# A change to a kernel

A Trainium2 kernel in raw Bass. Each change is traced through the code before it is run; then its result is given, and at the end why.

## The inputs

From the reference program:

~~~python
kernel_name = 'mk_adj_preln_d2_adj_r2_8fb99b'
~~~

The reference program's inputs, by name, type and shape:

~~~text
x: float32 [2048, 256]
adj: float32 [2048, 2048]
L0_gnn_W_sa: float32 [256, 256]
L0_gnn_a_sa: float32 [1, 512]
L0_gnn_W_gcnb: float32 [256, 256]
L0_gnn_b_gcnb: float32 [256]
L0_gnn_Wa: float32 [1, 512]
L0_gnn_ba: float32 [1]
L0_gnn_Wb: float32 [1, 512]
L0_gnn_bb: float32 [1]
L1_gnn_weight: float32 [256, 256]
L1_gnn_bias: float32 [256]
L1_gnn_node_w: float32 [256, 1]
L1_gnn_edge_w: float32 [256, 256]
~~~

## The kernel

This version passes the check below. Parts that the changes do not touch are left out, as marked.

~~~python
import concourse.bass as bass
from concourse import mybir
from contextlib import ExitStack
def build_two_graph_blocks(nc: bass.Bass, x, adj, adj_t, W_sa, a_sa, W_gcnb, b_gcnb, Wa, ba, Wb, bb,
                           weight, bias, node_w, edge_w, out):
    f32, f32r = mybir.dt.float32, mybir.dt.float32r
    ALU = mybir.AluOpType
    ACT = mybir.ActivationFunctionType
    AX = mybir.AxisListType
    RED = bass.bass_isa.ReduceOp
    P = 128
    N, D = x.shape
    KD = D // P
    NT = N // P
    GT = 4
    GN = GT * P
    NG = N // GN
    PAIRS = NT // 2
    EW = 4
    ER = 4
    ZR = 3
    DX = D + 2
    DE = D + 4
    GCN_AFTER = [2, 4, 6, 7]
    SLOPE = 0.01
    NEG_BIG = 9.0e15
    F32_MAX = 3.0e38
    EPS_LN, EPS_ATT = 1e-5, 1e-5
    ctx = ExitStack()
    with ctx:
        def sb(name, shape, dt=f32, on=ctx):
            return on.enter_context(nc.sbuf_tensor(name, shape, dt))
        def sem(name):
            return ctx.enter_context(nc.semaphore(name))
        x_sb = sb("x_sb", [P, NT, D])
        z_sb = sb("z_sb", [P, ZR, GT, D])
        stage_hi = sb("stage_hi", [P, 2, KD, GN], f32r)
        stage_lo = sb("stage_lo", [P, 2, KD, GN], f32r)
        ident = sb("ident", [P, P])
        stats = sb("stats", [P, NT, 6])
        mean_var = sb("mean_var", [P, NT, 2])
# ... lines 42 to 78 left out
        hh_hi = sb("hh_hi", [P, KD, N], f32r)
        hh_lo = sb("hh_lo", [P, KD, N], f32r)
        s_hl = sb("s_hl", [P, NT, 2, D], f32r)
        w1_hi = sb("w1_hi", [P, KD, 2 * D + 2], f32r)
        w1_lo = sb("w1_lo", [P, KD, 2 * D + 2], f32r)
        mask = sb("mask", [P, 2, N])
        em = sb("em", [P, 2, N])
        pt_hi = sb("pt_hi", [P, 2, NT, P], f32r)
        pt_lo = sb("pt_lo", [P, 2, NT, P], f32r)
        hs_hi = sb("hs_hi", [P, 2, KD, P], f32r)
        hs_lo = sb("hs_lo", [P, 2, KD, P], f32r)
        row_max2 = sb("row_max2", [P, 2, 2])
        neg_max = sb("neg_max", [P, 2])
        row_sum = sb("row_sum", [P, 2])
        row_rsum = sb("row_rsum", [P, 2])
        row_flag = sb("row_flag", [P, 2])
        row_coef = sb("row_coef", [P, 2])
        o_part = sb("o_part", [P, 2, D])
        o_sb = sb("o_sb", [P, 2, D])
# ... lines 98 to 105 left out
        node_att = sb("node_att", [P, NT])
        ps = ctx.enter_context(nc.psum_tensor("ps", [P, 8, GN], f32))
# ... lines 108 to 137 left out
        h1_done, h1_hi, h1_lo = sem("h1_done"), sem("h1_hi"), sem("h1_lo")
# ... lines 139 to 141 left out
            sem("natt_ready"))
        mask_loaded = [sem("mask_loaded0"), sem("mask_loaded1")]
        mask_ready = sem("mask_ready")
        hs_ready = sem("hs_ready")
        e_done = sem("e_done")
        em_ready = sem("em_ready")
        nmax_ready, p_ready = sem("nmax_ready"), sem("p_ready")
        t_done = sem("t_done")
        pthi_ready, ptlo_ready = sem("pthi_ready"), sem("ptlo_ready")
        o_done, op_ready, o_ready = sem("o_done"), sem("op_ready"), sem("o_ready")
        rr_ready, rf_ready, rc_ready = sem("rr_ready"), sem("rf_ready"), sem("rc_ready")
        out_stored = [sem("out_stored0"), sem("out_stored1")]
        xg = x.rearrange("(g t p) d -> g p t d", t=GT, p=P)
        adjt_v = adj_t.rearrange("(q t p) n -> q p t n", q=4, p=P)
        adj_v = adj.rearrange("(t p) n -> t p n", p=P)
        out_v = out.rearrange("(t p) d -> t p d", p=P)
        def z_rows(n):
            if n < NG + 2:
                return z_sb[:, n % ZR, :, :]
            return em[:, n % 2, 0:GT * D].rearrange("p (t d) -> p t d", t=GT)
        def kview(w):
            return w.rearrange("(k p) c -> p k c", p=P)
        def three_products(pe_out, lhs_hi, lhs_lo, rhs_hi, rhs_lo):
            terms = [(lhs_hi, rhs_hi), (lhs_hi, rhs_lo), (lhs_lo, rhs_hi)]
            for n, (a, b) in enumerate(terms):
                for k in range(KD):
                    last = nc.tensor.matmul(pe_out, a(k), b(k), start=(n == 0 and k == 0),
                                            stop=(n == 2 and k == KD - 1))
            return last
        block = ctx.enter_context(nc.Block())
        @block.sync
        def _(sp):
            for g in range(NG):
                sp.dma_start(x_sb[:, g * GT:(g + 1) * GT, :], xg[g]).then_inc(x_loaded[g], 16)
                if g == 0:
                    sp.dma_start(w0_raw[:, :, 0, 0:D], kview(W_sa)).then_inc(w0_loaded, 16)
                    sp.dma_start(a_bc[:, :], a_sa[0].partition_broadcast(P)).then_inc(w0_loaded, 16)
                    sp.dma_start(w0_raw[:, :, 1, 0:D], kview(W_gcnb)).then_inc(w0_loaded, 16)
            sp.dma_start(bgc_bc[:, :], b_gcnb.partition_broadcast(P)).then_inc(vec_loaded, 16)
            sp.dma_start(bias_bc[:, :], bias.partition_broadcast(P)).then_inc(vec_loaded, 16)
            sp.dma_start(gate_bias[:, 0:1], ba.partition_broadcast(P)).then_inc(vec_loaded, 16)
            sp.dma_start(gate_bias[:, 1:2], bb.partition_broadcast(P)).then_inc(vec_loaded, 16)
            sp.dma_start(w1_raw[:, :, 0:D], kview(edge_w)).then_inc(w1_loaded, 16)
            sp.dma_start(w1_raw[:, :, D:2 * D], kview(weight)).then_inc(w1_loaded, 16)
            sp.dma_start(w1_raw[:, :, 2 * D:2 * D + 1], kview(node_w),
                         allow_slow_non_contiguous=True).then_inc(w1_loaded, 16)
            sp.wait_ge(e_used, ER + NG * PAIRS)
            sp.wait_ge(x1_kept, NG)
            for t in range(2):
                sp.dma_start(mask[:, t, :], adj_v[t]).then_inc(mask_loaded[t], 16)
            with sp.Fori(0, NT // 2 - 1) as i:
                for s in range(2):
                    sp.wait_ge(em_ready, i * 4 + 2 * s + 2)
                    sp.dma_start(mask[:, s, :], adj_v[i * 2 + s + 2]).then_inc(mask_loaded[s], 16)
                for s in range(2):
                    sp.wait_ge(o_ready, i * 2 + s + 1)
                    sp.dma_start(out_v[i * 2 + s], o_sb[:, s, :]).then_inc(out_stored[s], 16)
            for s in range(2):
                sp.wait_ge(o_ready, NT - 1 + s)
                sp.dma_start(out_v[NT - 2 + s], o_sb[:, s, :]).then_inc(out_stored[s], 16)
            for s in range(2):
                sp.wait_ge(out_stored[s], 16 * (NT // 2))
        @block.gpsimd
        def _(pool):
            def load_adj_quarter(b, q):
                pool.dma_start(adj_ring[:, q * 4:(q + 1) * 4, :],
                               adjt_v[q][:, :, bass.ds(b * GN, GN)]).then_inc(adj_loaded[q], 16)
            nc.gpsimd.memset(ident[:, :], 0.0).then_inc(ident_z, 1)
            nc.gpsimd.memset(minus_half[:, :], -0.5)
            nc.gpsimd.memset(w0_raw[:, :, 0, D:DX], 0.0)
            nc.gpsimd.memset(w0_raw[:, :, 0, DX + 1:DE], 0.0)
            nc.gpsimd.memset(w1_raw[:, :, 2 * D + 1:2 * D + 2], 0.0)
            pool.wait_ge(ident_z, 1)
            nc.gpsimd.affine_select(out=ident[:, :], in_=ident[:, :], compare_op=ALU.not_equal, fill=1.0, base=0,
                                    pattern=[[-1, P]], channel_multiplier=1).then_inc(consts_ready, 1)
            def group_rstd(n):
                g = n % NG
                sl = slice(g * GT, (g + 1) * GT)
                pool.wait_ge(mv_ready, GT * (n + 1))
                if n >= NG:
                    pool.wait_ge(z_ready, g + 1)
                nc.gpsimd.tensor_scalar(rstd[:, sl], mean_var[:, sl, 1], EPS_LN, None, ALU.add).then_inc(ve_ready, 1)
                pool.wait_ge(ve_ready, n + 1)
                nc.gpsimd.tensor_tensor(rstd[:, sl], rstd[:, sl], minus_half[:, sl], ALU.pow
                                        ).then_inc(rstd_ready, 1)
            for g in range(NG):
                group_rstd(g)
                load_adj_quarter(0, g)
            with pool.Fori(1, NG) as b:
                for q in range(4):
                    pool.wait_ge(adj_pe, b * 4 + (q + 1 - 4))
                    pool.wait_ge(ew_m, b * PAIRS + (2 * q + 2 - PAIRS))
                    load_adj_quarter(b, q)
            for g in range(NG):
                group_rstd(NG + g)
            pool.wait_ge(vec_loaded, 64)
            nc.gpsimd.tensor_scalar(bias_bc[:, :], bias_bc[:, :], 0.5, None, ALU.add).then_inc(xbias_ready, 1)
            pool.wait_ge(xbias_ready, 1)
            for g in range(NG):
                xs = x_sb[:, g * GT:(g + 1) * GT, :]
                pool.wait_ge(z_ready, NG + g + 1)
                if g == NG - 1:
                    pool.wait_ge(x1_kept, NG)
                nc.gpsimd.tensor_tensor(xs, xs, bias_bc[:, :].unsqueeze(1).broadcast_to([P, GT, D]), ALU.add
                                        ).then_inc(xbias_ready, 1)
            def stage_row(i, s):
                nc.gpsimd.tensor_copy(hs_hi[:, s, :, :], hh_hi[:, :, bass.ds(i * P, P)].bitcast(f32))
                nc.gpsimd.tensor_copy(hs_lo[:, s, :, :], hh_lo[:, :, bass.ds(i * P, P)].bitcast(f32)
                                      ).then_inc(hs_ready, 1)
            pool.wait_ge(h1_hi, 2 * NG)
            pool.wait_ge(h1_lo, 2 * NG)
            stage_row(2, 0)
            stage_row(3, 1)
            pool.wait_ge(vmax_s, 1)
            nc.gpsimd.partition_all_reduce(v_gmax[:, :], v_max[:, :], P, RED.max).then_inc(vgmax_s, 1)
            pool.wait_ge(vexp_s, 1)
            nc.gpsimd.partition_all_reduce(v_gsum[:, :], v_sum[:, :], P, RED.add).then_inc(vgsum_s, 1)
            with pool.Fori(2, NT // 2) as i:
                for s in range(2):
                    pool.wait_ge(e_done, i * 4 + (2 * s + 2 - 4))
                    stage_row(i * 2 + s, s)
        @block.scalar
        def _(act):
            def relu_stage(n):
                act.wait_ge(tr_done, n + 1)
                if 2 <= n < NG + 2:
                    act.wait_ge(g_done, GT * min(n - 1, NG))
                if n >= NG + 2:
                    act.wait_ge(s1_done, GT * (n - NG - 1))
                tb = 0 if n < NG else 4
                nc.scalar.activation(stage_hi[:, n % 2, :, :], ps[:, tb:tb + 2, :], ACT.Relu).then_inc(sthi_ready, 1)
            for side in range(2):
                for c, w in enumerate((Wa, Wb)):
                    col = D + 2 * side + c
                    act.dma_start(w0_raw[:, :, 1, col:col + 1],
                                  w[0:1, side * D:(side + 1) * D].rearrange("o (k p) -> p k o", p=P),
                                  allow_slow_non_contiguous=True).then_inc(cols_loaded, 16)
            act.wait_ge(consts_ready, 1)
            act.wait_ge(cols_loaded, 4 * 16)
            act.wait_ge(w0_loaded, 3 * 16)
            act.wait_ge(u_ready, 2 * KD)
            nc.scalar.copy(ul_hi[:, :, :], u_left[:, :].unsqueeze(2).broadcast_to([P, KD, P]))
            nc.scalar.copy(w0_hi[:, :, :, :], w0_raw[:, :, :, :]).then_inc(wsplit_hi, 1)
            relu_stage(0)
            for g in range(NG):
                act.wait_ge(sl_done, g + 1)
                nc.scalar.copy(sl_bc[:, g * GN:(g + 1) * GN], ps[:, 6 + g % 2, :]).then_inc(sl_ready, 1)
                for t in range(GT):
                    if t == 2 and g + 1 < NG:
# ... lines 291 to 293 left out
                    b0 = 2 + 2 * (j % 2)
                    nc.scalar.copy(ab_hi[:, j, :, :], ps[:, b0:b0 + 2, 0:DE]).then_inc(g_hi, 1)
            def score_sum(b, p):
                if p >= PAIRS:
                    b, p = b + 1, p - PAIRS
                for h in range(2):
                    last = nc.scalar.activation(ew[:, p % EW, h, :], sl_bc[:, bass.ds(b * GN, GN)], ACT.Identity,
                                                bias=s_right[:, 2 * p + h:2 * p + h + 1])
                last.then_inc(ew_s, 1)
            def score_exp(b, p):
                act.wait_ge(ew_z, b * PAIRS + p + 1)
                w = ew[:, p % EW, :, :]
                nc.scalar.activation(w, w, ACT.Exp, scale=-1.0).then_inc(ew_x, 1)
            def score_hi(b, p):
                act.wait_ge(ew_m, b * PAIRS + p + 1)
                act.wait_ge(e_used, b * PAIRS + p + 1)
                nc.scalar.copy(e_hi[:, p % ER, :, :], ew[:, p % EW, :, :]).then_inc(ehi_ready, 1)
            def score_block(b, first, last):
                for p in range(PAIRS):
                    if not last or p + 2 < PAIRS:
# ... lines 314 to 330 left out
            def attention_part(b, y):
                act.wait_ge(coef_ready, b + 1)
                for t in range(GT):
                    last = nc.scalar.activation(y[:, t, :], ps[:, t, 0:D], ACT.Copy, scale=coef_a[:, t:t + 1])
                last.then_inc(xa_free, 1)
            def y_tanh(b, y):
                act.wait_ge(y_ready, b + 1)
                nc.scalar.activation(y, y, ACT.Tanh, scale=0.5).then_inc(yt_ready, 1)
            def keep_x1(b, y):
                act.wait_ge(x1_ready, b + 1)
                nc.scalar.copy(x_sb[:, bass.ds(b * GT, GT), :], y).then_inc(x1_kept, 1)
            act.wait_ge(sr_ready, 1)
            act.wait_ge(sl_ready, NG)
# ... lines 344 to 351 left out
            act.wait_ge(w1_loaded, 48)
            nc.scalar.copy(w1_hi[:, :, :], w1_raw[:, :, :]).then_inc(w1_hi_s, 1)
            act.wait_ge(tr_done, NG + 1)
            attention_part(NG - 1, y_end)
            for g in range(NG):
                for m in range(KD):
                    n = g * KD + m
                    act.wait_ge(h1_done, n + 1)
                    nc.scalar.copy(hh_hi[:, m, g * GN:(g + 1) * GN], ps[:, 6 + m, :]).then_inc(h1_hi, 1)
                if g < NG - 1:
                    relu_stage(NG + g + 1)
                if g == 0:
                    y_tanh(NG - 1, y_end)
                for t in range(GT):
                    j = g * GT + t
                    act.wait_ge(s1_done, j + 1)
                    nc.scalar.copy(s_hl[:, j, 0, :], ps[:, t, 0:D]).then_inc(s1_hi, 1)
                if g == 0:
                    keep_x1(NG - 1, y_end)
            def make_mask(s, n):
                act.wait_ge(mask_loaded[s], n)
                nc.scalar.activation(mask[:, s, :], mask[:, s, :], ACT.Copy, bias=-NEG_BIG, scale=NEG_BIG
                                     ).then_inc(mask_ready, 1)
            def exp_row(i, s):
                act.wait_ge(nmax_ready, i + 1)
                nc.scalar.activation(em[:, s, :], em[:, s, :], ACT.Exp, bias=neg_max[:, s:s + 1],
                                     accum_out=row_sum[:, s:s + 1]).then_inc(p_ready, 1)
            def transposed_hi(i, s, q):
                act.wait_ge(t_done, i * 4 + q + 1)
                nc.scalar.copy(pt_hi[:, s, 4 * q:4 * q + 4, :],
                               ps[:, 4 + q % 2, :].rearrange("p (t c) -> p t c", t=4)).then_inc(pthi_ready, 1)
            make_mask(0, 16)
            make_mask(1, 16)
            exp_row(0, 0)
            act.wait_ge(vneg_s, 1)
            nc.scalar.activation(v_exp[:, :], v_sb[:, :], ACT.Exp, bias=v_ngmax[:, 0:1],
                                 accum_out=v_sum[:, :]).then_inc(vexp_s, 1)
            with act.Fori(0, NT // 2 - 1) as i:
                for s in range(2):
                    for q in range(4):
                        transposed_hi(i * 2 + s, s, q)
                    make_mask(s, i * 16 + 32)
                    exp_row(i * 2 + s + 1, 1 - s)
            for s in range(2):
                for q in range(4):
                    transposed_hi(NT - 2 + s, s, q)
                if s == 0:
                    exp_row(NT - 1, 1)
        @block.vector
        def _(dve):
            dve.sem_inc(elo_ready, EW)
# ... lines 403 to 405 left out
            def group_stats(g):
                dve.wait_ge(x_loaded[g], 16)
                for j in range(g * GT, (g + 1) * GT):
                    nc.vector.bn_stats(stats[:, j, :], x_sb[:, j, :]).then_inc(stats_d, 1)
                for j in range(g * GT, (g + 1) * GT):
                    dve.wait_ge(stats_d, j + 1)
                    nc.vector.bn_aggr(mean_var[:, j, :], stats[:, j, :]).then_inc(mv_ready, 1)
            def normalise(n):
# ... lines 414 to 416 left out
                if ZR <= n < NG + 2:
                    dve.wait_ge(tr_done, n - ZR + 1)
                for t in range(GT):
                    j = g * GT + t
# ... lines 421 to 423 left out
            def relu_stage_lo(n):
                dve.wait_ge(sthi_ready, n + 1)
                tb = 0 if n < NG else 4
                nc.vector.scalar_tensor_tensor(out=stage_lo[:, n % 2, :, :], in0=ps[:, tb:tb + 2, :], scalar=0.0,
                                               in1=stage_hi[:, n % 2, :, :].bitcast(f32), op0=ALU.max,
                                               op1=ALU.subtract).then_inc(stlo_ready, 1)
            def score_weights():
                dve.wait_ge(w0_loaded, 3 * 16)
                for k in range(KD):
                    for side, dst in enumerate((u_left[:, k:k + 1], w0_raw[:, k, 0, DX:DX + 1])):
                        nc.vector.tensor_tensor_reduce(out=u_junk[:, 2 * k + side, :], in0=w0_raw[:, k, 0, 0:D],
                                                       in1=a_bc[:, side * D:(side + 1) * D], scale=1.0, scalar=0.0,
                                                       op0=ALU.mult, op1=ALU.add, accum_out=dst).then_inc(u_ready, 1)
            def split_weights_lo():
                dve.wait_ge(u_ready, 2 * KD)
                ul_b = u_left[:, :].unsqueeze(2).broadcast_to([P, KD, P])
                dve.wait_ge(wsplit_hi, 1)
                nc.vector.tensor_tensor(ul_lo[:, :, :], ul_b, ul_hi[:, :, :].bitcast(f32), ALU.subtract)
                nc.vector.tensor_tensor(w0_lo[:, :, :, :], w0_raw[:, :, :, :], w0_hi[:, :, :, :].bitcast(f32),
                                        ALU.subtract).then_inc(wsplit, 1)
            group_stats(0)
            score_weights()
# ... lines 446 to 451 left out
            for g in range(NG):
                for t in range(GT):
# ... lines 454 to 458 left out
                    nc.vector.tensor_tensor(ab_lo[:, j, :, :], ps[:, b0:b0 + 2, 0:DE],
                                            ab_hi[:, j, :, :].bitcast(f32), ALU.subtract).then_inc(g_lo, 1)
                    if t == 2 and g + 2 < NG:
                        normalise(g + 2)
# ... lines 463 to 476 left out
            def leaky_relu(b, p):
                if p >= PAIRS:
                    b, p = b + 1, p - PAIRS
                dve.wait_ge(ew_s, b * PAIRS + p + 1)
                w = ew[:, p % EW, :, :]
                nc.vector.scalar_tensor_tensor(out=w, in0=w, scalar=SLOPE, in1=w, op0=ALU.mult, op1=ALU.max
                                               ).then_inc(ew_z, 1)
            def mask_pair(b, p):
                if p >= PAIRS:
                    b, p = b + 1, p - PAIRS
                if p % 2 == 0:
                    dve.wait_ge(adj_loaded[p // 2], b * 16 + 16)
                dve.wait_ge(ew_x, b * PAIRS + p + 1)
                w = ew[:, p % EW, :, :]
                nc.vector.scalar_tensor_tensor(out=w, in0=w, scalar=F32_MAX,
                                               in1=adj_ring[:, 2 * p:2 * p + 2, :].bitcast(f32), op0=ALU.min,
                                               op1=ALU.mult).then_inc(ew_m, 1)
            def score_lo(b, p):
                dve.wait_ge(ehi_ready, b * PAIRS + p + 1)
                nc.vector.tensor_tensor(e_lo[:, p % ER, :, :], ew[:, p % EW, :, :],
                                        e_hi[:, p % ER, :, :].bitcast(f32), ALU.subtract).then_inc(elo_ready, 1)
            def read_gcn(b):
                dve.wait_ge(adj_pe, b * 4 + 4)
                nc.vector.tensor_tensor(gate_z[:, :, :], ps[:, 4:8, D:DX], gate_x[:, bass.ds(b * GT, GT), :], ALU.add
                                        ).then_inc(gz_ready, 1)
                nc.vector.tensor_tensor(yb, ps[:, 4:8, 0:D], bgc_bc[:, :].unsqueeze(1).broadcast_to([P, GT, D]),
                                        ALU.add).then_inc(xb_free, 1)
            def make_gates(b):
                dve.wait_ge(gt_ready, b + 1)
                nc.vector.tensor_scalar(gate[:, :, :], gate_t[:, :, :], 0.5, 0.5, ALU.mult, ALU.add
                                        ).then_inc(gate_ready, 1)
            def attention_coefs(b):
                dve.wait_ge(e_used, b * PAIRS + (ER + PAIRS))
                dve.wait_ge(gate_ready, b + 1)
                nc.vector.tensor_scalar(e_sum[:, :], ps[:, 0:4, D], EPS_ATT, None, ALU.add).then_inc(esum_ready, 1)
                dve.wait_ge(esum_ready, b + 1)
                nc.vector.reciprocal(e_rsum[:, :], e_sum[:, :]).then_inc(ersum_ready, 1)
                dve.wait_ge(ersum_ready, b + 1)
                nc.vector.tensor_tensor(coef_a[:, :], e_rsum[:, :], gate[:, :, 0], ALU.mult).then_inc(coef_ready, 1)
            def make_y(b, y):
                dve.wait_ge(xa_free, b + 2)
                for t in range(GT):
                    last = nc.vector.scalar_tensor_tensor(out=y[:, t, :], in0=yb[:, t, :], scalar=gate[:, t, 1:2],
                                                          in1=y[:, t, :], op0=ALU.mult, op1=ALU.add)
                last.then_inc(y_ready, 1)
            def update_x(b, y):
                dve.wait_ge(yt_ready, b + 1)
                nc.vector.scalar_tensor_tensor(out=y, in0=y, scalar=0.5, in1=x_sb[:, bass.ds(b * GT, GT), :],
                                               op0=ALU.mult, op1=ALU.add).then_inc(x1_ready, 1)
# ... lines 526 to 574 left out
            for g in range(NG):
                for m in range(KD):
                    n = g * KD + m
                    if m == KD - 1 and g < NG - 1:
                        relu_stage_lo(NG + g + 1)
                    dve.wait_ge(h1_hi, n + 1)
                    nc.vector.tensor_tensor(hh_lo[:, m, g * GN:(g + 1) * GN], ps[:, 6 + m, :],
                                            hh_hi[:, m, g * GN:(g + 1) * GN].bitcast(f32), ALU.subtract
                                            ).then_inc(h1_lo, 1)
                if g == 0:
                    update_x(NG - 1, y_end)
# ... lines 586 to 588 left out
                for t in range(GT):
# ... lines 590 to 592 left out
                    nc.vector.tensor_tensor(s_hl[:, j, 1, :], ps[:, t, 0:D], s_hl[:, j, 0, :].bitcast(f32),
                                            ALU.subtract).then_inc(s1_lo, 1)
            dve.wait_ge(s1_lo, NT)
            nc.vector.tensor_reduce(v_max[:, :], v_sb[:, :], AX.X, ALU.max).then_inc(vmax_s, 1)
            def masked_half(i, s, h):
                dve.wait_ge(e_done, i * 2 + h + 1)
                dve.wait_ge(mask_ready, i + 1)
                if not (isinstance(i, int) and i == 0 and h == 0):
                    dve.wait_ge(em_ready, i * 2 + h)
                nc.vector.memset(wait_cell[:, :], 0.0)
                nc.vector.tensor_tensor_reduce(
                    out=em[:, s, h * 1024:(h + 1) * 1024], in0=ps[:, 2 * h:2 * h + 2, :],
                    in1=mask[:, s, h * 1024:(h + 1) * 1024].rearrange("p (a b) -> p a b", a=2),
                    scale=1.0, scalar=-3.0e38, op0=ALU.add, op1=ALU.max,
                    accum_out=row_max2[:, s, h:h + 1]).then_inc(em_ready, 1)
            def row_maximum(i, s):
                dve.wait_ge(em_ready, i * 2 + 2)
                nc.vector.tensor_reduce(neg_max[:, s:s + 1], row_max2[:, s, :], AX.X, ALU.max, negate=True
                                        ).then_inc(nmax_ready, 1)
            def transposed_lo(i, s, q):
                dve.wait_ge(pthi_ready, i * 4 + q + 1)
                nc.vector.tensor_tensor(pt_lo[:, s, 4 * q:4 * q + 4, :],
                                        ps[:, 4 + q % 2, :].rearrange("p (t c) -> p t c", t=4),
                                        pt_hi[:, s, 4 * q:4 * q + 4, :].bitcast(f32), ALU.subtract
                                        ).then_inc(ptlo_ready, 1)
            def finish_row(i, s, stored):
                dve.wait_ge(p_ready, i + 1)
                nc.vector.reciprocal(row_rsum[:, s:s + 1], row_sum[:, s:s + 1]).then_inc(rr_ready, 1)
                nc.vector.tensor_scalar(row_flag[:, s:s + 1], neg_max[:, s:s + 1], 0.5 * NEG_BIG,
                                        node_att[:, bass.ds(i, 1)], ALU.is_lt, ALU.mult).then_inc(rf_ready, 1)
                dve.wait_ge(rr_ready, i + 1)
                dve.wait_ge(rf_ready, i + 1)
                nc.vector.tensor_tensor(row_coef[:, s:s + 1], row_rsum[:, s:s + 1], row_flag[:, s:s + 1], ALU.mult
                                        ).then_inc(rc_ready, 1)
                dve.wait_ge(rc_ready, i + 1)
                dve.wait_ge(o_done, i + 1)
                if stored is not None:
                    dve.wait_ge(out_stored[s], stored)
                nc.vector.scalar_tensor_tensor(out=o_part[:, s, :], in0=ps[:, 6 + s, D:2 * D],
                                               scalar=row_coef[:, s:s + 1], in1=x_sb[:, bass.ds(i, 1), :].squeeze(1),
                                               op0=ALU.mult, op1=ALU.add).then_inc(op_ready, 1)
                dve.wait_ge(op_ready, i + 1)
                nc.vector.scalar_tensor_tensor(out=o_sb[:, s, :], in0=ps[:, 6 + s, 0:D],
                                               scalar=row_coef[:, s:s + 1], in1=o_part[:, s, :],
                                               op0=ALU.mult, op1=ALU.add).then_inc(o_ready, 1)
            def node_attention():
                dve.wait_ge(vgsum_s, 1)
                nc.vector.reciprocal(v_rsum[:, :], v_gsum[:, :]).then_inc(vr_s, 1)
                dve.wait_ge(vr_s, 1)
                nc.vector.tensor_scalar(node_att[:, :], v_exp[:, :], v_rsum[:, 0:1], None, ALU.mult
                                        ).then_inc(natt_ready, 1)
                dve.wait_ge(natt_ready, 1)
                dve.wait_ge(xbias_ready, NG + 1)
            def row_pair_step(i, s, stored):
                masked_half(i + 1, 1 - s, 0)
                transposed_lo(i, s, 0)
                transposed_lo(i, s, 1)
                masked_half(i + 1, 1 - s, 1)
                row_maximum(i + 1, 1 - s)
                transposed_lo(i, s, 2)
                transposed_lo(i, s, 3)
                if isinstance(i, int) and i == 0:
                    node_attention()
                finish_row(i, s, stored)
            masked_half(0, 0, 0)
            masked_half(0, 0, 1)
            row_maximum(0, 0)
            dve.wait_ge(vgmax_s, 1)
            nc.vector.tensor_scalar(v_ngmax[:, :], v_gmax[:, :], -1.0, None, ALU.mult).then_inc(vneg_s, 1)
            row_pair_step(0, 0, None)
            row_pair_step(1, 1, None)
            with dve.Fori(1, NT // 2 - 1) as i:
                for s in range(2):
                    row_pair_step(i * 2 + s, s, i * 16)
            row_pair_step(NT - 2, 0, 16 * (NT // 2 - 1))
            for q in range(4):
                transposed_lo(NT - 1, 1, q)
            finish_row(NT - 1, 1, 16 * (NT // 2 - 1))
        @block.tensor
        def _(pe):
            def transpose_group(n):
                tb = 0 if n < NG else 4
                pe.wait_ge(z_ready, n + 1)
                if n == 0:
                    pe.wait_ge(consts_ready, 1)
                if n == NG:
                    pe.wait_ge(xb_free, NG + 1)
                if n >= 1:
                    pe.wait_ge(sthi_ready, n)
                    pe.wait_ge(stlo_ready, n)
                for t in range(GT):
                    for k in range(KD):
                        last = nc.tensor.transpose(ps[:, tb + k, t * P:(t + 1) * P],
                                                   z_rows(n)[:, t, k * P:(k + 1) * P], ident[:, :])
                last.then_inc(tr_done, 1)
            def stage(part, n, cols):
                return lambda k: part[:, n % 2, k, cols]
            transpose_group(0)
            for g in range(NG):
# ... lines 692 to 698 left out
                three_products(ps[:, 6 + g % 2, :], lambda k: ul_hi[:, k, :], lambda k: ul_lo[:, k, :],
                               stage(stage_hi, g, every), stage(stage_lo, g, every)).then_inc(sl_done, 1)
                for t in range(GT):
                    if t == 2 and g + 1 < NG:
# ... lines 703 to 754 left out
            for g in range(NG):
# ... lines 756 to 759 left out
                for m in range(KD):
                    if g >= 1:
                        pe.wait_ge(h1_lo, (g - 1) * KD + m + 1)
                    rows = slice(m * P, (m + 1) * P)
                    three_products(ps[:, 6 + m, :], lambda k: w1_hi[:, k, rows], lambda k: w1_lo[:, k, rows],
                                   stage(stage_hi, n, every), stage(stage_lo, n, every)).then_inc(h1_done, 1)
                if g < NG - 1:
                    transpose_group(n + 1)
                for t in range(GT):
# ... lines 769 to 773 left out
                    wide = slice(D, 2 * D + 2)
                    three_products(ps[:, t, 0:DX], stage(stage_hi, n, cols), stage(stage_lo, n, cols),
                                   lambda k: w1_hi[:, k, wide], lambda k: w1_lo[:, k, wide]).then_inc(s1_done, 1)
            def score_half(i, s, h):
                if isinstance(i, int) and i < 2:
                    rows = slice(i * P, (i + 1) * P)
                    lhs_hi, lhs_lo = (lambda k: hh_hi[:, k, rows]), (lambda k: hh_lo[:, k, rows])
                else:
                    lhs_hi, lhs_lo = (lambda k: hs_hi[:, s, k, :]), (lambda k: hs_lo[:, s, k, :])
                if isinstance(i, int) and i == 0:
                    pe.wait_ge(s1_lo, NT - 2 + 2 * h)
                else:
                    pe.wait_ge(em_ready, i * 2 + (h - 1))
                for c in range(2 * h, 2 * h + 2):
                    cols = slice(c * GN, (c + 1) * GN)
                    last = three_products(ps[:, c, :], lhs_hi, lhs_lo, lambda k: hh_hi[:, k, cols],
                                          lambda k: hh_lo[:, k, cols])
                last.then_inc(e_done, 1)
            def transpose_quarter(i, s, q, first):
                if q >= 2 or not first:
                    pe.wait_ge(ptlo_ready, i * 4 + (q - 1))
                for t in range(4):
                    last = nc.tensor.transpose(ps[:, 4 + q % 2, t * P:(t + 1) * P],
                                               em[:, s, (4 * q + t) * P:(4 * q + t + 1) * P], ident[:, :])
                last.then_inc(t_done, 1)
            def row_products(i, s, first):
                if not first:
                    pe.wait_ge(o_ready, i - 1)
                for q in range(4):
                    pe.wait_ge(ptlo_ready, i * 4 + q + 1)
                    for j in range(4 * q, 4 * q + 4):
                        def hi_product():
                            return nc.tensor.matmul(ps[:, 6 + s, :], pt_hi[:, s, j, :], s_hl[:, j, :, :],
                                                    start=(j == 0), stop=(j == NT - 1))
                        if j == 0:
                            hi_product()
                        last = nc.tensor.matmul(ps[:, 6 + s, 0:D], pt_lo[:, s, j, :], s_hl[:, j, 0, :], start=False,
                                                stop=False)
                        if j > 0:
                            last = hi_product()
                last.then_inc(o_done, 1)
            def row_step(i, s, first, first_o):
                if not (isinstance(i, int) and i == 0):
                    pe.wait_ge(hs_ready, i)
                score_half(i + 1, 1 - s, 0)
                pe.wait_ge(p_ready, i + 1)
                transpose_quarter(i, s, 0, first)
                transpose_quarter(i, s, 1, first)
                score_half(i + 1, 1 - s, 1)
                transpose_quarter(i, s, 2, first)
                transpose_quarter(i, s, 3, first)
                row_products(i, s, first_o)
            pe.wait_ge(h1_lo, KD * NG)
            score_half(0, 0, 0)
            score_half(0, 0, 1)
            row_step(0, 0, True, True)
            row_step(1, 1, False, True)
            with pe.Fori(1, NT // 2 - 1) as i:
                for s in range(2):
                    row_step(i * 2 + s, s, False, False)
            row_step(NT - 2, 0, False, False)
            pe.wait_ge(p_ready, NT)
            for q in range(4):
                transpose_quarter(NT - 1, 1, q, False)
            row_products(NT - 1, 1, False)
_INS = ["x", "adj", "adj_t", "L0_gnn_W_sa", "L0_gnn_a_sa", "L0_gnn_W_gcnb", "L0_gnn_b_gcnb", "L0_gnn_Wa", "L0_gnn_ba",
        "L0_gnn_Wb", "L0_gnn_bb", "L1_gnn_weight", "L1_gnn_bias", "L1_gnn_node_w", "L1_gnn_edge_w"]
def kernel(**inputs):
    import numpy as _np
    import concourse.bacc as _bacc
    from concourse import mybir as _mybir
    from concourse.bass_utils import run_bass_kernel_spmd as _run
    nc = _bacc.Bacc("TRN2", target_bir_lowering=False, num_devices=1)
    arrays, args = {}, []
    for name in _INS:
        a = _np.asarray(inputs["adj"]).T if name == "adj_t" else inputs[name]
        a = _np.ascontiguousarray(a)
        arrays[f"in_{name}_dram"] = a
        args.append(nc.dram_tensor(f"in_{name}_dram", a.shape, _mybir.dt.from_np(a.dtype), kind="ExternalInput").ap())
    x = arrays["in_x_dram"]
    args.append(nc.dram_tensor("out_0_dram", x.shape, _mybir.dt.from_np(x.dtype), kind="ExternalOutput").ap())
    build_two_graph_blocks(nc, *args)
    r = _run(nc, [arrays], core_ids=[0])
    return r.results[0]["out_0_dram"]
~~~

## The check

Each version is built for the chip and then run in the instruction-level simulator with its race detector on. The run must end, and the outputs must be finite and agree with the reference within bounds. A version can fail by a data race, a semaphore race, a deadlock, NaN or inf, wrong values, a read of memory that it has not written, or a refusal by the build. The simulator fills memory that was never written with NaN and refuses most reads of bytes that still belong to an earlier tile.

## Change 1, to the kernel above

~~~diff
--- before.py
+++ after.py
@@ -22,6 +22,8 @@
     DX = D + 2
     DE = D + 4
     GCN_AFTER = [2, 4, 6, 7]
+    HALF = NT // 2
+    KEPT_A = 56
     SLOPE = 0.01
     NEG_BIG = 9.0e15
     F32_MAX = 3.0e38
@@ -33,9 +35,12 @@
         def sem(name):
             return ctx.enter_context(nc.semaphore(name))
         x_sb = sb("x_sb", [P, NT, D])
-        z_sb = sb("z_sb", [P, ZR, GT, D])
-        stage_hi = sb("stage_hi", [P, 2, KD, GN], f32r)
-        stage_lo = sb("stage_lo", [P, 2, KD, GN], f32r)
+        early = ExitStack()
+        with early:
+            z_sb = sb("z_sb", [P, ZR, GT, D], f32, early)
+            stage_hi = sb("stage_hi", [P, 2, KD, GN], f32r, early)
+            stage_lo = sb("stage_lo", [P, 2, KD, GN], f32r, early)
+        kept_a = sb("kept_a", [P, KEPT_A, P])
         ident = sb("ident", [P, P])
         stats = sb("stats", [P, NT, 6])
         mean_var = sb("mean_var", [P, NT, 2])
@@ -83,10 +88,9 @@
         w1_lo = sb("w1_lo", [P, KD, 2 * D + 2], f32r)
         mask = sb("mask", [P, 2, N])
         em = sb("em", [P, 2, N])
-        pt_hi = sb("pt_hi", [P, 2, NT, P], f32r)
-        pt_lo = sb("pt_lo", [P, 2, NT, P], f32r)
-        hs_hi = sb("hs_hi", [P, 2, KD, P], f32r)
-        hs_lo = sb("hs_lo", [P, 2, KD, P], f32r)
+        pt_hi = sb("pt_hi", [P, NT, P], f32r)
+        pt_lo = sb("pt_lo", [P, NT, P], f32r)
+        kept_b = sb("kept_b", [P, 11 + 10 + 9 + 8, P])
         row_max2 = sb("row_max2", [P, 2, 2])
         neg_max = sb("neg_max", [P, 2])
         row_sum = sb("row_sum", [P, 2])
@@ -142,7 +146,7 @@
             sem("natt_ready"))
         mask_loaded = [sem("mask_loaded0"), sem("mask_loaded1")]
         mask_ready = sem("mask_ready")
-        hs_ready = sem("hs_ready")
+        kept_ready = sem("kept_ready")
         e_done = sem("e_done")
         em_ready = sem("em_ready")
         nmax_ready, p_ready = sem("nmax_ready"), sem("p_ready")
@@ -159,6 +163,18 @@
             if n < NG + 2:
                 return z_sb[:, n % ZR, :, :]
             return em[:, n % 2, 0:GT * D].rearrange("p (t d) -> p t d", t=GT)
+        def kept_strip(i, k0, k1):
+            r = i % HALF
+            at = sum(NT - 1 - n for n in range(r if r < 4 else 4))
+            if r >= 4:
+                at = sum(NT - 1 - n for n in range(4, r))
+            home = kept_a if r < 4 else kept_b
+            return home[:, at + k0 - i - 1:at + k1 - i - 1, :]
+        def kept_span(i, h):
+            return max(i + 1, h * HALF), (h + 1) * HALF
+        def kept_count(i, h):
+            spans = [(n, g) for n in range(i + 1) for g in range(2) if (n, g) <= (i, h)]
+            return sum(k0 < k1 for k0, k1 in (kept_span(n, g) for n, g in spans))
         def kview(w):
             return w.rearrange("(k p) c -> p k c", p=P)
         def three_products(pe_out, lhs_hi, lhs_lo, rhs_hi, rhs_lo):
@@ -189,16 +205,13 @@
             sp.wait_ge(x1_kept, NG)
             for t in range(2):
                 sp.dma_start(mask[:, t, :], adj_v[t]).then_inc(mask_loaded[t], 16)
-            with sp.Fori(0, NT // 2 - 1) as i:
-                for s in range(2):
-                    sp.wait_ge(em_ready, i * 4 + 2 * s + 2)
-                    sp.dma_start(mask[:, s, :], adj_v[i * 2 + s + 2]).then_inc(mask_loaded[s], 16)
-                for s in range(2):
-                    sp.wait_ge(o_ready, i * 2 + s + 1)
-                    sp.dma_start(out_v[i * 2 + s], o_sb[:, s, :]).then_inc(out_stored[s], 16)
-            for s in range(2):
-                sp.wait_ge(o_ready, NT - 1 + s)
-                sp.dma_start(out_v[NT - 2 + s], o_sb[:, s, :]).then_inc(out_stored[s], 16)
+            for i in range(NT + 1):
+                if i + 2 < NT:
+                    sp.wait_ge(em_ready, 2 * i + 2)
+                    sp.dma_start(mask[:, i % 2, :], adj_v[i + 2]).then_inc(mask_loaded[i % 2], 16)
+                if i >= 1:
+                    sp.wait_ge(o_ready, i)
+                    sp.dma_start(out_v[i - 1], o_sb[:, (i - 1) % 2, :]).then_inc(out_stored[(i - 1) % 2], 16)
             for s in range(2):
                 sp.wait_ge(out_stored[s], 16 * (NT // 2))
         @block.gpsimd
@@ -244,22 +257,10 @@
                     pool.wait_ge(x1_kept, NG)
                 nc.gpsimd.tensor_tensor(xs, xs, bias_bc[:, :].unsqueeze(1).broadcast_to([P, GT, D]), ALU.add
                                         ).then_inc(xbias_ready, 1)
-            def stage_row(i, s):
-                nc.gpsimd.tensor_copy(hs_hi[:, s, :, :], hh_hi[:, :, bass.ds(i * P, P)].bitcast(f32))
-                nc.gpsimd.tensor_copy(hs_lo[:, s, :, :], hh_lo[:, :, bass.ds(i * P, P)].bitcast(f32)
-                                      ).then_inc(hs_ready, 1)
-            pool.wait_ge(h1_hi, 2 * NG)
-            pool.wait_ge(h1_lo, 2 * NG)
-            stage_row(2, 0)
-            stage_row(3, 1)
             pool.wait_ge(vmax_s, 1)
             nc.gpsimd.partition_all_reduce(v_gmax[:, :], v_max[:, :], P, RED.max).then_inc(vgmax_s, 1)
             pool.wait_ge(vexp_s, 1)
             nc.gpsimd.partition_all_reduce(v_gsum[:, :], v_sum[:, :], P, RED.add).then_inc(vgsum_s, 1)
-            with pool.Fori(2, NT // 2) as i:
-                for s in range(2):
-                    pool.wait_ge(e_done, i * 4 + (2 * s + 2 - 4))
-                    stage_row(i * 2 + s, s)
         @block.scalar
         def _(act):
             def relu_stage(n):
@@ -376,27 +377,37 @@
                 act.wait_ge(nmax_ready, i + 1)
                 nc.scalar.activation(em[:, s, :], em[:, s, :], ACT.Exp, bias=neg_max[:, s:s + 1],
                                      accum_out=row_sum[:, s:s + 1]).then_inc(p_ready, 1)
-            def transposed_hi(i, s, q):
+            def transposed_hi(i, q):
                 act.wait_ge(t_done, i * 4 + q + 1)
-                nc.scalar.copy(pt_hi[:, s, 4 * q:4 * q + 4, :],
+                nc.scalar.copy(pt_hi[:, 4 * q:4 * q + 4, :],
                                ps[:, 4 + q % 2, :].rearrange("p (t c) -> p t c", t=4)).then_inc(pthi_ready, 1)
+            def keep_scores(i, h):
+                k0, k1 = kept_span(i, h)
+                if k0 < k1:
+                    act.wait_ge(em_ready, 2 * i + h + 1)
+                    strip = ps[:, 0:4, :].rearrange("p c (t n) -> p (c t) n", n=P)
+                    nc.scalar.copy(kept_strip(i, k0, k1), strip[:, k0:k1, :]).then_inc(kept_ready, 1)
             make_mask(0, 16)
             make_mask(1, 16)
+            keep_scores(0, 0)
             exp_row(0, 0)
+            keep_scores(0, 1)
             act.wait_ge(vneg_s, 1)
             nc.scalar.activation(v_exp[:, :], v_sb[:, :], ACT.Exp, bias=v_ngmax[:, 0:1],
                                  accum_out=v_sum[:, :]).then_inc(vexp_s, 1)
-            with act.Fori(0, NT // 2 - 1) as i:
-                for s in range(2):
-                    for q in range(4):
-                        transposed_hi(i * 2 + s, s, q)
-                    make_mask(s, i * 16 + 32)
-                    exp_row(i * 2 + s + 1, 1 - s)
-            for s in range(2):
-                for q in range(4):
-                    transposed_hi(NT - 2 + s, s, q)
-                if s == 0:
-                    exp_row(NT - 1, 1)
+            for i in range(NT):
+                transposed_hi(i, 0)
+                transposed_hi(i, 1)
+                if i + 1 < NT:
+                    keep_scores(i + 1, 0)
+                transposed_hi(i, 2)
+                transposed_hi(i, 3)
+                if i + 1 < NT:
+                    keep_scores(i + 1, 1)
+                if i + 2 < NT:
+                    make_mask(i % 2, 16 * (i // 2 + 2))
+                if i + 1 < NT:
+                    exp_row(i + 1, (i + 1) % 2)
         @block.vector
         def _(dve):
             dve.sem_inc(elo_ready, EW)
@@ -597,7 +608,7 @@
             def masked_half(i, s, h):
                 dve.wait_ge(e_done, i * 2 + h + 1)
                 dve.wait_ge(mask_ready, i + 1)
-                if not (isinstance(i, int) and i == 0 and h == 0):
+                if i > 0 or h > 0:
                     dve.wait_ge(em_ready, i * 2 + h)
                 nc.vector.memset(wait_cell[:, :], 0.0)
                 nc.vector.tensor_tensor_reduce(
@@ -609,17 +620,17 @@
                 dve.wait_ge(em_ready, i * 2 + 2)
                 nc.vector.tensor_reduce(neg_max[:, s:s + 1], row_max2[:, s, :], AX.X, ALU.max, negate=True
                                         ).then_inc(nmax_ready, 1)
-            def transposed_lo(i, s, q):
+            def transposed_lo(i, q):
                 dve.wait_ge(pthi_ready, i * 4 + q + 1)
-                nc.vector.tensor_tensor(pt_lo[:, s, 4 * q:4 * q + 4, :],
+                nc.vector.tensor_tensor(pt_lo[:, 4 * q:4 * q + 4, :],
                                         ps[:, 4 + q % 2, :].rearrange("p (t c) -> p t c", t=4),
-                                        pt_hi[:, s, 4 * q:4 * q + 4, :].bitcast(f32), ALU.subtract
+                                        pt_hi[:, 4 * q:4 * q + 4, :].bitcast(f32), ALU.subtract
                                         ).then_inc(ptlo_ready, 1)
             def finish_row(i, s, stored):
                 dve.wait_ge(p_ready, i + 1)
                 nc.vector.reciprocal(row_rsum[:, s:s + 1], row_sum[:, s:s + 1]).then_inc(rr_ready, 1)
                 nc.vector.tensor_scalar(row_flag[:, s:s + 1], neg_max[:, s:s + 1], 0.5 * NEG_BIG,
-                                        node_att[:, bass.ds(i, 1)], ALU.is_lt, ALU.mult).then_inc(rf_ready, 1)
+                                        node_att[:, i:i + 1], ALU.is_lt, ALU.mult).then_inc(rf_ready, 1)
                 dve.wait_ge(rr_ready, i + 1)
                 dve.wait_ge(rf_ready, i + 1)
                 nc.vector.tensor_tensor(row_coef[:, s:s + 1], row_rsum[:, s:s + 1], row_flag[:, s:s + 1], ALU.mult
@@ -629,7 +640,7 @@
                 if stored is not None:
                     dve.wait_ge(out_stored[s], stored)
                 nc.vector.scalar_tensor_tensor(out=o_part[:, s, :], in0=ps[:, 6 + s, D:2 * D],
-                                               scalar=row_coef[:, s:s + 1], in1=x_sb[:, bass.ds(i, 1), :].squeeze(1),
+                                               scalar=row_coef[:, s:s + 1], in1=x_sb[:, i, :],
                                                op0=ALU.mult, op1=ALU.add).then_inc(op_ready, 1)
                 dve.wait_ge(op_ready, i + 1)
                 nc.vector.scalar_tensor_tensor(out=o_sb[:, s, :], in0=ps[:, 6 + s, 0:D],
@@ -643,31 +654,27 @@
                                         ).then_inc(natt_ready, 1)
                 dve.wait_ge(natt_ready, 1)
                 dve.wait_ge(xbias_ready, NG + 1)
-            def row_pair_step(i, s, stored):
-                masked_half(i + 1, 1 - s, 0)
-                transposed_lo(i, s, 0)
-                transposed_lo(i, s, 1)
-                masked_half(i + 1, 1 - s, 1)
-                row_maximum(i + 1, 1 - s)
-                transposed_lo(i, s, 2)
-                transposed_lo(i, s, 3)
-                if isinstance(i, int) and i == 0:
+            def row_step(i):
+                s = i % 2
+                if i + 1 < NT:
+                    masked_half(i + 1, 1 - s, 0)
+                transposed_lo(i, 0)
+                transposed_lo(i, 1)
+                if i + 1 < NT:
+                    masked_half(i + 1, 1 - s, 1)
+                    row_maximum(i + 1, 1 - s)
+                transposed_lo(i, 2)
+                transposed_lo(i, 3)
+                if i == 0:
                     node_attention()
-                finish_row(i, s, stored)
+                finish_row(i, s, 16 * (i // 2) if i >= 2 else None)
             masked_half(0, 0, 0)
             masked_half(0, 0, 1)
             row_maximum(0, 0)
             dve.wait_ge(vgmax_s, 1)
             nc.vector.tensor_scalar(v_ngmax[:, :], v_gmax[:, :], -1.0, None, ALU.mult).then_inc(vneg_s, 1)
-            row_pair_step(0, 0, None)
-            row_pair_step(1, 1, None)
-            with dve.Fori(1, NT // 2 - 1) as i:
-                for s in range(2):
-                    row_pair_step(i * 2 + s, s, i * 16)
-            row_pair_step(NT - 2, 0, 16 * (NT // 2 - 1))
-            for q in range(4):
-                transposed_lo(NT - 1, 1, q)
-            finish_row(NT - 1, 1, 16 * (NT // 2 - 1))
+            for i in range(NT):
+                row_step(i)
         @block.tensor
         def _(pe):
             def transpose_group(n):
@@ -774,68 +781,63 @@
                     wide = slice(D, 2 * D + 2)
                     three_products(ps[:, t, 0:DX], stage(stage_hi, n, cols), stage(stage_lo, n, cols),
                                    lambda k: w1_hi[:, k, wide], lambda k: w1_lo[:, k, wide]).then_inc(s1_done, 1)
-            def score_half(i, s, h):
-                if isinstance(i, int) and i < 2:
-                    rows = slice(i * P, (i + 1) * P)
-                    lhs_hi, lhs_lo = (lambda k: hh_hi[:, k, rows]), (lambda k: hh_lo[:, k, rows])
-                else:
-                    lhs_hi, lhs_lo = (lambda k: hs_hi[:, s, k, :]), (lambda k: hs_lo[:, s, k, :])
-                if isinstance(i, int) and i == 0:
+            def score_half(i, h):
+                if i == 0:
                     pe.wait_ge(s1_lo, NT - 2 + 2 * h)
                 else:
-                    pe.wait_ge(em_ready, i * 2 + (h - 1))
+                    pe.wait_ge(em_ready, 2 * i + (h - 1))
+                    pe.wait_ge(kept_ready, kept_count(i - 1, 1 if i == HALF else h))
+                rows = slice(i * P, (i + 1) * P)
                 for c in range(2 * h, 2 * h + 2):
-                    cols = slice(c * GN, (c + 1) * GN)
-                    last = three_products(ps[:, c, :], lhs_hi, lhs_lo, lambda k: hh_hi[:, k, cols],
-                                          lambda k: hh_lo[:, k, cols])
+                    for j in range(4 * c, min(4 * c + 4, i)):
+                        t = j - 4 * c
+                        last = nc.tensor.transpose(ps[:, c, t * P:(t + 1) * P], kept_strip(j, i, i + 1).squeeze(1),
+                                                   ident[:, :])
+                    j0 = max(4 * c, i)
+                    if j0 < 4 * c + 4:
+                        cols = slice(j0 * P, (c + 1) * GN)
+                        last = three_products(ps[:, c, (j0 - 4 * c) * P:GN], lambda k: hh_hi[:, k, rows],
+                                              lambda k: hh_lo[:, k, rows], lambda k: hh_hi[:, k, cols],
+                                              lambda k: hh_lo[:, k, cols])
                 last.then_inc(e_done, 1)
-            def transpose_quarter(i, s, q, first):
-                if q >= 2 or not first:
+            def transpose_quarter(i, q):
+                if i > 0 or q >= 2:
                     pe.wait_ge(ptlo_ready, i * 4 + (q - 1))
                 for t in range(4):
-                    last = nc.tensor.transpose(ps[:, 4 + q % 2, t * P:(t + 1) * P],
-                                               em[:, s, (4 * q + t) * P:(4 * q + t + 1) * P], ident[:, :])
+                    j = 4 * q + t
+                    last = nc.tensor.transpose(ps[:, 4 + q % 2, t * P:(t + 1) * P], em[:, i % 2, j * P:(j + 1) * P],
+                                               ident[:, :])
                 last.then_inc(t_done, 1)
-            def row_products(i, s, first):
-                if not first:
+            def row_products(i):
+                if i >= 2:
                     pe.wait_ge(o_ready, i - 1)
                 for q in range(4):
                     pe.wait_ge(ptlo_ready, i * 4 + q + 1)
                     for j in range(4 * q, 4 * q + 4):
                         def hi_product():
-                            return nc.tensor.matmul(ps[:, 6 + s, :], pt_hi[:, s, j, :], s_hl[:, j, :, :],
+                            return nc.tensor.matmul(ps[:, 6 + i % 2, :], pt_hi[:, j, :], s_hl[:, j, :, :],
                                                     start=(j == 0), stop=(j == NT - 1))
                         if j == 0:
                             hi_product()
-                        last = nc.tensor.matmul(ps[:, 6 + s, 0:D], pt_lo[:, s, j, :], s_hl[:, j, 0, :], start=False,
+                        last = nc.tensor.matmul(ps[:, 6 + i % 2, 0:D], pt_lo[:, j, :], s_hl[:, j, 0, :], start=False,
                                                 stop=False)
                         if j > 0:
                             last = hi_product()
                 last.then_inc(o_done, 1)
-            def row_step(i, s, first, first_o):
-                if not (isinstance(i, int) and i == 0):
-                    pe.wait_ge(hs_ready, i)
-                score_half(i + 1, 1 - s, 0)
+            pe.wait_ge(h1_lo, KD * NG)
+            score_half(0, 0)
+            score_half(0, 1)
+            for i in range(NT):
+                if i + 1 < NT:
+                    score_half(i + 1, 0)
                 pe.wait_ge(p_ready, i + 1)
-                transpose_quarter(i, s, 0, first)
-                transpose_quarter(i, s, 1, first)
-                score_half(i + 1, 1 - s, 1)
-                transpose_quarter(i, s, 2, first)
-                transpose_quarter(i, s, 3, first)
-                row_products(i, s, first_o)
-            pe.wait_ge(h1_lo, KD * NG)
-            score_half(0, 0, 0)
-            score_half(0, 0, 1)
-            row_step(0, 0, True, True)
-            row_step(1, 1, False, True)
-            with pe.Fori(1, NT // 2 - 1) as i:
-                for s in range(2):
-                    row_step(i * 2 + s, s, False, False)
-            row_step(NT - 2, 0, False, False)
-            pe.wait_ge(p_ready, NT)
-            for q in range(4):
-                transpose_quarter(NT - 1, 1, q, False)
-            row_products(NT - 1, 1, False)
+                transpose_quarter(i, 0)
+                transpose_quarter(i, 1)
+                if i + 1 < NT:
+                    score_half(i + 1, 1)
+                transpose_quarter(i, 2)
+                transpose_quarter(i, 3)
+                row_products(i)
 _INS = ["x", "adj", "adj_t", "L0_gnn_W_sa", "L0_gnn_a_sa", "L0_gnn_W_gcnb", "L0_gnn_b_gcnb", "L0_gnn_Wa", "L0_gnn_ba",
         "L0_gnn_Wb", "L0_gnn_bb", "L1_gnn_weight", "L1_gnn_bias", "L1_gnn_node_w", "L1_gnn_edge_w"]
 def kernel(**inputs):
~~~

### Trace

1. The diff in order.
 - Constants `HALF` = 8 and `KEPT_A` = 56 are added.
 - `z_sb`, `stage_hi` and `stage_lo` go on a stack `early` that closes, and `kept_a` is allocated after it.
 - `pt_hi` and `pt_lo` lose their factor 2, `hs_*` disappear, and `kept_b` of 38 blocks arrives.
 - `hs_ready` becomes `kept_ready`.
 - Helpers `kept_strip`, `kept_span` and `kept_count` are added.
 - Sync: one unrolled loop for mask loads and output stores.
 - GpSimd: `stage_row` and its waits go.
 - ScalarE: `keep_scores` copies PSUM banks 0-3, and the loop is reordered.
 - VectorE: unrolled `row_step`.
 - TensorE: `score_half` transposes kept blocks for columns below the diagonal; the rest is unrolled.

2. Space. With NT=16, D=256, KD=2, GN=512, `z_sb` is 3·4·256·4 = 12288 bytes and each stage buffer is 2·2·512·4 = 8192, together 28672. `kept_a` is 56·128·4 = 28672, an exact fit. Freed elsewhere: 16384 from `pt_*` and 4096 from `hs_*`, 20480 in all; `kept_b` takes 38·512 = 19456. The net is 1024 bytes less, so growth cannot cause a refusal.

3. Are the indices within bounds? For r<4, `at` is 0, 15, 29, 42, and row 3 ends at 42+12 = 54 ≤ 56. For r≥4, `at` is 0, 11, 21, 30, and row 7 ends at 38. Row 14 has r=6, at 21, one block. Row 15 has an empty span in both halves. All are inside.

4. Does a later row destroy blocks still needed? Row 8 shares `at`=0 with row 0 and writes k=9..15 to slots 0..6. Row 0 holds k=1..7 in those slots and k=8..15 in 7..14. Row 15 still needs row 0's k=15, slot 14, which is untouched. Row 9 writes slots 15..20, which held row 1's k=2..7. Row 12 writes 0..2 of `kept_b`, row 4's k=5..7. In general row r+8 writes 7-r blocks over row r's 7-r blocks below 8, which only rows up to 7 read. The last such reader is `score_half(7, 0)`. Row 8's copy waits `em_ready` 18, which follows `e_done` 18, issued on TensorE after row 7. The Trainium skill's TensorE page states that matmuls complete in program order, so the read is over.

5. Is `kept_a` written while the old tenants are live? Its first write is `keep_scores(0, 0)`, behind `em_ready` 1 and hence `e_done` 1. `score_half(0, 0)` follows `pe.wait_ge(h1_lo, KD * NG)` and every TensorE product that reads the stages. The ScalarE and VectorE writers of the stages feed those products. `z_rows` uses `z_sb` only for n<6, since n≥6 uses `em`. VectorE's reads of `stage_hi` precede `stlo_ready`, needed by the products. The region is quiet. `normalise` is partly left out, but it feeds `z_ready`, which the transposes wait for.

6. Are kept blocks written before each read? `kept_count(i, h)` adds two per row for rows 0..6 and one for rows 7..14. ScalarE issues copies in exactly that order, so counts match.
 - i=1, h=0: waits 1, reads strip 0 block 1, from span (0,0).
 - i=7, h=0: waits `kept_count(6,0)` = 13, the copy (6,0), which includes block 7.
 - i=8, h=0: needs block 8 of rows 0..7, which lies in each row's second span, the last of them (7,1). The special case waits `kept_count(7,1)` = 15. Closed.
 - i=9, h=1: reads row 8 block 9, waits `kept_count(8,1)` = 16. Closed.
 - i=15, h=1: waits 22, through (14,1).

7. Bank reuse in 0-3. `score_half(i, h)` overwrites banks 2h and 2h+1. VectorE's reads are covered by `em_ready` ≥ 2i+h-1, ScalarE's by the same `kept_count(i-1, h)`. ScalarE copies only after `em_ready` 2i+h+1, so it never shares a bank with the VectorE read of that half. The spans are split at block 8, so a copy of half 0 stays in banks 0-1 while TensorE writes 2-3.

8. Does a mixed bank lose data? At i=5, c=1: block 4 is transposed into columns 0..127, then the products run with `start=True` on columns 128..511. The PSUM page of the Trainium skill says `first_mm` clears bits, not data, and nothing accumulates on the transposed columns afterwards. The group's own bits stay set through its six matmuls. At i=6, c=0: four transposes and no products; `last` is set. Every column is written.

9. Is the transposed value the right one? Block (j,i) is hi·hi + hi·lo + lo·hi, a symmetric sum apart from rounding order. The copy takes unmasked values from `ps`, since the mask result goes to `em`. Values agree. The transpose operands are f32 strip and f32 `ident`, as with `em`; the copy reads PSUM on ScalarE, which may.

10. Is the single `pt_hi` overwritten while `row_products(i-1)` reads it? `transposed_hi(i, q)` waits `t_done` 4i+q+1, and that transpose is issued on TensorE after `row_products(i-1)`. In-order completion closes it. `pt_lo` follows through `pthi_ready`.

11. Deadlock. Start: ScalarE makes both masks; `keep_scores(0, 0)` needs `em_ready` 1, given by VectorE; `exp_row(0, 0)` needs `nmax_ready` 1, given without kept counts; then the count reaches 2. TensorE i=0: `score_half(1, 0)` needs count 1, then `p_ready` 1, two transposes, then count 2. ScalarE's `keep_scores(1, 0)` needs `em_ready` 3, which VectorE gives before `transposed_lo(0, 0)`. Quarter 2 needs `ptlo_ready` 1. `keep_scores(1, 1)` needs `em_ready` 4, from `masked_half(1, 1)`, placed before the later quarters. Middle, i=7: count 15 comes from ScalarE's trip 6. Last, i=15: on TensorE only quarters and `row_products` remain. No cycle.

12. Sync loop: i=0 loads row 2 after `em_ready` 2; i=1 loads row 3 and stores row 0; i=16 stores row 15. `finish_row(2)` waits `out_stored[0]` 16, stored at i=1 after `em_ready` 4, already given in VectorE trip 0. `make_mask` thresholds 32, 32, 48 match the loads. Each output slot's store is waited for before its next, so counts cannot mix.

13. Removed staging: TensorE now reads `hh_hi` and `hh_lo` rows directly, covered by `h1_lo` 8, which implies `h1_hi`. GpSimd's reduces keep `vmax_s` and `vexp_s`. `row_sum` reuse: `exp_row(i+1)` waits `nmax_ready` i+2, after `finish_row(i-1)`.

14. Remaining doubt: the late tensors after `kept_b` sit 1024 bytes lower, possibly over early ones in the omitted allocation lines; nothing printed shows a conflict. The riskiest new access is `score_half(8, 0)` reading block 8 of row 7, closed by `1 if i == HALF else h`; next is `kept_a` on the old stages, closed by `em_ready` 1. No fault was found, so the forecast is a pass.

Verdict before the run: it passes the check (chance of passing: 87 in 100).

### Result

The version passed the check. It also gave the right result on a Trainium2 chip.

## Why change 1 passed

A near version failed with a data race:

~~~text
RaceCondition: Single-core race (core 0)
READ(kept_b) without proper synchronization with prior op WRITE(kept_b) which is Activation instruction #274, but this READ is only synchronized with Activation instructions through #273.
Prior Instruction I-768 : ACT TensorCopy wait:S[em_ready]>=16 out=[dt.float32@kept_b_set+3840:[[4864, 128], [1, 1024]]] in=[dt.float32@ps_set+1024:[[4096, 128], [1, 1024]]]  update:S[kept_ready]++1
[cut]
~~~

From that version to this one:

~~~diff
--- before.py
+++ after.py
@@ -787,5 +787,5 @@
                 else:
                     pe.wait_ge(em_ready, 2 * i + (h - 1))
-                    pe.wait_ge(kept_ready, kept_count(i - 1, h))
+                    pe.wait_ge(kept_ready, kept_count(i - 1, 1 if i == HALF else h))
                 rows = slice(i * P, (i + 1) * P)
                 for c in range(2 * h, 2 * h + 2):
~~~

The easiest place to break is TensorE's kept reads in row 8's first half. `score_half(8, 0)` transposes `kept_strip(j, 8, 9)` for j = 0..7. Block 8 lies in each row's second span, because `kept_span(7, 0)` is (8, 8), empty, and `kept_span(7, 1)` is (8, 16). Copies are made in order: two per row for rows 0..6 give 14, and the copy for (7, 1) is the fifteenth.

The near version waited for `kept_count(i - 1, h)`, which is `kept_count(7, 0)` = 14. That count leaves (7, 1) unordered. Its message names that copy: `S[em_ready]>=16` is 2·7+1+1. Offset 3840 is 30·128, row 7's start in `kept_b`. The 1024 columns are eight blocks, read from `ps` at 1024, the start of bank 2. The read was covered only through ScalarE instruction #273, one short of #274. The message does not print the reader; `score_half(8, 0)` is the likely one.

With `1 if i == HALF else h` the wait is 15. Row 7 and earlier read only blocks up to 7, and from row 9 the half-0 wait is already at least 15. The deciding rule, from the code and the message, is that TensorE's waits before the read must reach the copy that wrote the block.

The trace in hindsight. The forecast was right. Step 6 decided it: it recounted `kept_count(7,1)` = 15 and saw that block 8 of rows 0..7 lies in the second span, exactly where the near version failed. The recounts hold: 13 for i=7, 16 for i=9 h=1, 22 for i=15, and a net 1024 bytes less in step 2. Step 14 left open whether late tensors overlap early ones in the omitted allocation lines; that doubt rested on left-out lines, and the simulator pass with the right chip result shows no harm from it. Step 5's view of `normalise` also rested partly on left-out lines.

To carry over. When tiles saved per half are later read by the row that crosses the halfway point, count by hand which copy wrote the block that row reads, and check that the wait reaches that copy even where the reader's own half index is the lower one.
